# A change to a kernel

A Trainium2 kernel in Tile for eight cores. Each change is traced through the code before it is run; then its result is given, and at the end why.

## The inputs

From the reference program:

~~~python
kernel_name = 'mk_xattn_ffn_d2_seqx_r4_cdb3c2'
~~~

The reference program's inputs, by name, type and shape, before any split over the cores:

~~~text
x: bfloat16 [32, 128, 1024]
ctx_4096: bfloat16 [32, 128, 1024]
L0_ffn_W_base: bfloat16 [1024, 1024]
L0_ffn_b_base: bfloat16 [1024]
L0_ffn_W_router: bfloat16 [8, 1024]
L0_ffn_A_stack: bfloat16 [8, 16, 1024]
L0_ffn_B_stack: bfloat16 [8, 1024, 16]
L1_xattn_Wq: bfloat16 [128, 128]
L1_xattn_bq: bfloat16 [128]
L1_xattn_Wk: bfloat16 [128, 128]
L1_xattn_bk: bfloat16 [128]
L1_xattn_Wv: bfloat16 [128, 128]
L1_xattn_bv: bfloat16 [128]
L1_xattn_Wo: bfloat16 [128, 128]
L1_xattn_bo: bfloat16 [128]
L1_ffn_A: bfloat16 [4, 16, 1024]
L1_ffn_B: bfloat16 [4, 1024, 16]
L1_ffn_Wr: bfloat16 [4, 1024]
~~~

## The kernel

This version passes the check below.

~~~python
import numpy as np
import ml_dtypes
import concourse.bass as bass
import concourse.tile as tile
from concourse import mybir
from concourse.libnrt import PhysicalAddress, get_dma_mask_from_physical, logical_to_physical_core_id
F32 = mybir.dt.float32
BF = mybir.dt.bfloat16
ALU = mybir.AluOpType
ACT = mybir.ActivationFunctionType
AX = mybir.AxisListType
NB = 4
NBC = 2
NEG = -1.0e30
OFFSET = [0.0, 8.0, 28.0, 42.0]
def input_shard_spec():
    s = ("core_a", "core_b", "hbm")
    return {"x": (s, None, None), "ctx_4096": (s, None, None)}
def _dft_tables():
    l = np.arange(128)
    f, fi, h = np.arange(65), np.arange(1, 64), np.arange(64) + 0.5
    def c(ff):
        return np.cos(2 * np.pi * np.outer(ff, l) / 128)
    def s(ff):
        return -np.sin(2 * np.pi * np.outer(ff, l) / 128)
    def clamp(m):
        m = m.copy()
        m[:, 127] -= m.sum(1)
        return m
    w = np.full((65, 1), 2.0)
    w[0] = w[64] = 1.0
    g = np.vstack([w * c(f), 2 * s(fi)]) / 128
    go = 2 / 128 * np.vstack([c(h), s(h)])
    mb = np.vstack([c(f), c(fi)]).T
    mb[127, 0] += 128
    gc = g.copy()
    gc[0] = 0
    return [
        np.vstack([c(f), s(fi)]).T, np.vstack([s(f), c(fi)]).T,
        mb, np.vstack([s(f), -s(fi)]).T,
        clamp(np.vstack([c(h), c(h)])).T, clamp(np.vstack([s(h), -s(h)])).T,
        np.vstack([c(f), -s(fi)]).T, np.vstack([s(f), -c(fi)]).T,
        np.vstack([c(h), -s(h)]).T, np.vstack([s(h), -c(h)]).T,
        gc, 0.5 * g, 0.5 * go, np.eye(128),
    ]
def _tables():
    dft = np.concatenate(_dft_tables(), axis=1)
    p = np.arange(128)
    h, t = p // 16, p % 16
    sel = np.zeros((128, 16, 128))
    for i in range(16):
        sel[:, i, :] = (t[:, None] == i) & (h[:, None] == p[None, :] // 16)
    key = np.arange(32)
    mask = np.where((key[None] >= t[:, None]) & (key[None] <= t[:, None] + 15), 0.0, NEG)
    hm = ((h % 4)[:, None] == np.arange(4)[None]).astype(float)
    og = (p[:, None] // 32 == np.arange(4)[None]).astype(float)
    rest = np.concatenate([sel.reshape(128, -1), mask, hm, og], axis=1)
    return dft.astype(ml_dtypes.bfloat16), rest.astype(ml_dtypes.bfloat16)
def kernel(tc, ins, outs):
    nc = tc.nc
    out = outs[0]
    V, S, G, T = nc.vector, nc.scalar, nc.gpsimd, nc.tensor
    dft_np, rest_np = _tables()
    dft_d = nc.inline_tensor(dft_np, name="dft_tab")
    rest_d = nc.inline_tensor(rest_np, name="rest_tab")
    zero_d = nc.inline_tensor(np.zeros((128, 8192), ml_dtypes.bfloat16), name="zero_tab")
    from contextlib import ExitStack
    es = ExitStack()
    with es:
        cst = es.enter_context(tc.tile_pool(name="cst", bufs=1))
        psA_pool = es.enter_context(tc.tile_pool(name="psA", bufs=3, space=bass.MemoryType.PSUM))
        psB_pool = es.enter_context(tc.tile_pool(name="psB", bufs=2, space=bass.MemoryType.PSUM))
        sm = es.enter_context(tc.tile_pool(name="sm", bufs=3))
        def psA():
            return psA_pool.tile([128, 1024], F32, name="psA", tag="psA")
        def psB():
            return psB_pool.tile([128, 512], F32, name="psB", tag="psB")
        def psBb():
            return psB_pool.tile([128, 1024], BF, name="psBb", tag="psB")
        xs, cs = [], []
        dft = cst.tile([128, 14 * 128], BF, name="dft")
        rest = cst.tile([128, 2088], BF, name="rest")
        for b in range(NB):
            xb = cst.tile([128, 1024], BF, name=f"x{b}")
            cb = cst.tile([128, 1040], BF, name=f"c{b}")
            xs.append(xb)
            cs.append(cb)
        nc.sync.dma_start(out=xs[0][:], in_=ins["x"][0])
        nc.sync.dma_start(out=dft[:], in_=dft_d[:])
        nc.sync.dma_start(out=cs[0][:, 8:1032], in_=ins["ctx_4096"][0])
        nc.sync.dma_start(out=xs[1][:], in_=ins["x"][1])
        nc.sync.dma_start(out=cs[1][:, 8:1032], in_=ins["ctx_4096"][1])
        for b in range(NB):
            G.memset(cs[b][:, 0:8], 0.0)
            G.memset(cs[b][:, 1032:1040], 0.0)
        MA, MC, MB, MD, MBo, MDo, ME, MF, MEo, MFo, MG, MGe, MGo, ID = [
            dft[:, i * 128:(i + 1) * 128] for i in range(14)]
        NS = 2
        kps = [cst.tile([128, 1040], BF, name=f"kp{i}") for i in range(NS)]
        ptbd = [cst.tile([128, 16, 4, 128], BF, name=f"ptbd{i}") for i in range(NS)]
        vz = [cst.tile([128, 16, 8, 32], BF, name=f"vz{i}") for i in range(NS)]
        for i in range(NS):
            G.memset(kps[i][:, 0:8], 0.0)
            G.memset(kps[i][:, 1032:1040], 0.0)
        sums = {}
        recv = [nc.dram_tensor(f"recv_buf{b}", [8, 128, 1024], BF) for b in range(NB)]
        bqko = cst.tile([128, 4], BF, name="bqko")
        brow = cst.tile([1, 1024], BF, name="brow")
        bvraw = cst.tile([1, 128], BF, name="bvraw")
        ones = cst.tile([1, 128], BF, name="ones")
        mhalf = cst.tile([128, 1], F32, name="mhalf")
        V.memset(mhalf[:], -0.5)
        A0T = cst.tile([128, 8, 136], BF, name="A0T")
        WbT = cst.tile([128, 8, 1024], BF, name="WbT")
        B0T = cst.tile([128, 1024], BF, name="B0T")
        A1T = cst.tile([128, 8, 68], BF, name="A1T")
        B1T = cst.tile([64, 1024], BF, name="B1T")
        wT = cst.tile([128, 4, 128], BF, name="wT")
        bia = cst.tile([128, 3], F32, name="bia")
        vedge = cst.tile([1, 2, 4, 32], BF, name="vedge")
        hmf = cst.tile([128, 4], F32, name="hmf")
        wk = es.enter_context(tc.tile_pool(name="wk", bufs=2))
        A0raw = wk.tile([128, 1024], BF, name="A0raw", tag="q")
        A1raw = wk.tile([68, 1024], BF, name="A1raw", tag="q")
        W0raw = wk.tile([8, 1024], BF, name="W0raw", tag="P")
        B0raw = wk.tile([128, 8, 8, 16], BF, name="B0raw", tag="rex")
        B1raw = wk.tile([128, 8, 4, 16], BF, name="B1raw", tag="rex")
        wqkvo = wk.tile([128, 4, 128], BF, name="wqkvo", tag="o")
        Wbraw = ptbd[1][:].rearrange("p a b c -> p (a b c)").rearrange("p (n d) -> p n d", n=8)
        nc.sync.dma_start(out=A0raw[:], in_=ins["L0_ffn_A_stack"].rearrange("e r d -> (e r) d"))
        nc.sync.dma_start(out=W0raw[:], in_=ins["L0_ffn_W_router"][:, :])
        nc.sync.dma_start(out=Wbraw, in_=ins["L0_ffn_W_base"].rearrange("(n p) d -> p n d", p=128))
        nc.sync.dma_start(out=brow[:], in_=ins["L0_ffn_b_base"].rearrange("(a d) -> a d", a=1))
        for e in range(8):
            nc.sync.dma_start(out=B0raw[:, :, e, :], in_=ins["L0_ffn_B_stack"][e].rearrange("(n p) r -> p n r", p=128))
        nc.sync.dma_start(out=xs[2][:], in_=ins["x"][2])
        nc.sync.dma_start(out=cs[2][:, 8:1032], in_=ins["ctx_4096"][2])
        nc.sync.dma_start(out=rest[:], in_=rest_d[:])
        for i, n in enumerate(["q", "k", "v", "o"]):
            nc.sync.dma_start(out=wqkvo[:, i, :], in_=ins["L1_xattn_W" + n][:, :])
        for i, n in enumerate(["q", "k", "o", "v"]):
            nc.sync.dma_start(out=bqko[:, i:i + 1], in_=ins["L1_xattn_b" + n].rearrange("(d a) -> d a", a=1))
        nc.sync.dma_start(out=bvraw[:], in_=ins["L1_xattn_bv"].rearrange("(a d) -> a d", a=1))
        nc.sync.dma_start(out=A1raw[0:64, :], in_=ins["L1_ffn_A"].rearrange("e r d -> (e r) d"))
        nc.sync.dma_start(out=A1raw[64:68, :], in_=ins["L1_ffn_Wr"][:, :])
        for e in range(4):
            nc.sync.dma_start(out=B1raw[:, :, e, :], in_=ins["L1_ffn_B"][e].rearrange("(n p) r -> p n r", p=128))
        nc.sync.dma_start(out=xs[3][:], in_=ins["x"][3])
        nc.sync.dma_start(out=cs[3][:, 8:1032], in_=ins["ctx_4096"][3])
        def windows(t):
            a = t[:, 0:1024]
            return bass.AP(a.tensor, a.offset, [list(a.ap[0]), [16, 64], [1, 32]])
        V.memset(ones[:], 1.0)
        V.memset(vedge[:], 0.0)
        V.memset(vedge[:, 0, 0, 0:8], -1.0)
        V.memset(vedge[:, 1, 3, 24:32], -1.0)
        sel = rest[:, 0:2048].rearrange("p (t c) -> p t c", t=16)
        mask = rest[:, 2048:2080]
        og = rest[:, 2084:2088]
        def tr(ps, src, m):
            T.transpose(ps, src, ID[:m, :m])
        def weights():
            yield 1.0
            pst = psBb()
            for n in range(8):
                tr(pst[:, n * 128:(n + 1) * 128], A0raw[:, n * 128:(n + 1) * 128], 128)
            S.copy(A0T[:, :, 0:128], pst[:].rearrange("p (n c) -> p n c", n=8))
            yield 1.0
            pst = psBb()
            for n in range(8):
                tr(pst[:, n * 8:(n + 1) * 8], W0raw[:, n * 128:(n + 1) * 128], 8)
            S.copy(A0T[:, :, 128:136], pst[:, 0:64].rearrange("p (n c) -> p n c", n=8))
            for d in range(8):
                yield 1.0
                pst = psBb()
                for n in range(8):
                    tr(pst[:, n * 128:(n + 1) * 128], Wbraw[:, n, d * 128:(d + 1) * 128], 128)
                S.copy(WbT[:, d, :], pst[:])
            yield 1.0
            pst = psBb()
            for n in range(8):
                tr(pst[:, n * 128:(n + 1) * 128], B0raw[:, n, :, :].rearrange("p e r -> p (e r)"), 128)
            S.copy(B0T[:], pst[:])
            for i in range(NS):
                nc.sync.dma_start(out=vz[i][:].rearrange("p a b c -> p (a b c)"), in_=zero_d[:, 0:4096])
                nc.sync.dma_start(out=ptbd[i][:].rearrange("p a b c -> p (a b c)"), in_=zero_d[:, :])
            yield 1.0
            pst = psBb()
            for n in range(4):
                tr(pst[:, n * 128:(n + 1) * 128], wqkvo[:, n, :], 128)
            S.copy(wT[:], pst[:, 0:512].rearrange("p (n c) -> p n c", n=4))
            S.mul(bia[:, 0:1], bqko[:, 0:1], 0.25)
            S.copy(bia[:, 1:2], bqko[:, 1:2])
            V.tensor_copy(hmf[:], rest[:, 2080:2084])
            pso = psB()
            T.matmul(pso[:, 0:1], wT[:, 3, :], bqko[:, 3:4], start=True, stop=False)
            T.matmul(pso[:, 0:1], ID, bqko[:, 2:3], start=False, stop=True)
            V.tensor_copy(bia[:, 2:3], pso[:, 0:1])
            yield 1.0
            cm = sm.tile([128, 1], F32, name="cm")
            V.tensor_reduce(cm[0:68, :], A1raw[:], AX.X, ALU.add)
            V.tensor_scalar(cm[0:68, :], cm[0:68, :], 1.0 / 1024, None, ALU.mult)
            V.tensor_scalar(A1raw[:], A1raw[:], cm[0:68, 0:1], None, ALU.subtract)
            pst = psBb()
            for n in range(8):
                tr(pst[:, n * 68:(n + 1) * 68], A1raw[:, n * 128:(n + 1) * 128], 68)
            S.copy(A1T[:], pst[:, 0:544].rearrange("p (n c) -> p n c", n=8))
            yield 1.0
            pst = psBb()
            for n in range(8):
                tr(pst[0:64, n * 128:(n + 1) * 128], B1raw[:, n, :, :].rearrange("p e r -> p (e r)"), 128)
            S.copy(B1T[:], pst[0:64, :])
        def mm2(ps, lhsT, rhs, start, stop):
            for j in range(2):
                T.matmul(ps[:, j * 512:(j + 1) * 512], lhsT, rhs[:, j * 512:(j + 1) * 512], start=start, stop=stop)
        def layernorm(src, dst):
            st = sm.tile([128, 2, 6], F32, name="st")
            mv = sm.tile([128, 2], F32, name="mv")
            rs = sm.tile([128, 1], F32, name="rs")
            for j in range(2):
                V.bn_stats(out=st[:, j, :], in_=src[:, j * 512:(j + 1) * 512])
            V.bn_aggr(out=mv[:], in_=st[:])
            G.tensor_scalar(rs[:], mv[:, 1:2], 1e-5, None, ALU.add)
            G.tensor_tensor(rs[:], rs[:], mhalf[:], ALU.pow)
            V.tensor_scalar(dst, src, mv[:, 0:1], rs[:, 0:1], ALU.subtract, ALU.mult)
        def pool_stats(src, sx):
            sq = wk.tile([128, 1024], BF, name="sq", tag="xn")
            s2 = sm.tile([128, 1], F32, name="s2")
            mv = sm.tile([128, 1], F32, name="mv1")
            t = sm.tile([128, 1], F32, name="t1")
            rs = sm.tile([128, 1], F32, name="rs")
            S.activation(sq[:], src, ACT.Square, accum_out=s2[:])
            G.tensor_scalar(mv[:], sx, 1.0 / 1024, None, ALU.mult)
            G.tensor_scalar(t[:], mv[:], mv[:, 0:1], 1e-5, ALU.mult, ALU.subtract)
            G.tensor_scalar(t[:], s2[:], 1.0 / 1024, t[:, 0:1], ALU.mult, ALU.subtract)
            G.tensor_tensor(rs[:], t[:], mhalf[:], ALU.pow)
            return mv, rs
        def l0_attn(b):
            x, c = xs[b], cs[b][:, 8:1032]
            xn = wk.tile([128, 1024], BF, name="xn")
            layernorm(x[:], xn[:])
            yield 3.5
            sp = []
            for m in (MB, MD, MBo, MDo):
                p = psA()
                mm2(p, m, c, True, True)
                t = wk.tile([128, 1024], BF, name=f"sp{len(sp)}")
                S.copy(t[:], p[:])
                sp.append(t)
                yield 1.1
            Bt, Dt, Bo, Do = sp
            pr = []
            for m, t in ((MA, Bt), (MC, Dt)):
                p = psA()
                mm2(p, m, xn, True, True)
                q = wk.tile([128, 1024], BF, name=f"pr{len(pr)}", tag=f"pw{len(pr)}")
                V.tensor_tensor(q[:], p[:], t[:], ALU.mult)
                pr.append(q)
                yield 1.4
            cor = psA()
            for k in range(8):
                sl = slice(k * 128, (k + 1) * 128)
                T.matmul(cor[:, sl], pr[0][:, sl], MG, start=True, stop=False)
                T.matmul(cor[:, sl], pr[1][:, sl], MG, start=False, stop=True)
            top = sm.tile([128, 8, 8], F32, name="top")
            cr = wk.tile([128, 8, 128], F32, name="cr", bufs=1)
            v9 = sm.tile([128, 8], F32, name="v9")
            nv1 = sm.tile([128, 8], F32, name="nv1")
            ssum = sm.tile([128, 8], F32, name="ssum")
            rsum = sm.tile([128, 8], F32, name="rsum")
            e = wk.tile([128, 8, 128], BF, name="e", bufs=1)
            cs_ = wk.tile([128, 8, 128], F32, name="corS", bufs=1)
            S.copy(cs_[:], cor[:].rearrange("p (k t) -> p k t", k=8))
            w = wk.tile([128, 8, 128], BF, name="w")
            for k in range(8):
                V.max(out=top[:, k, :], in_=cs_[:, k, :])
            V.tensor_scalar(nv1[:], top[:, :, 0], -1.0, None, ALU.mult)
            yield 3.2
            for k in range(8):
                S.activation(e[:, k, :], cs_[:, k, :], ACT.Exp, bias=nv1[:, k:k + 1])
                V.match_replace(out=cr[:, k, :], in_to_replace=top[:, k, :], in_values=cs_[:, k, :], imm_value=-3.0e38)
            yield 2.0
            V.tensor_reduce(v9[:], cr[:], AX.X, ALU.max)
            for k in range(8):
                V.scalar_tensor_tensor(w[:, k, :], cs_[:, k, :], v9[:, k:k + 1], e[:, k, :], ALU.is_ge, ALU.mult, accum_out=ssum[:, k:k + 1])
            V.reciprocal(rsum[:], ssum[:])
            yield 3.5
            G.tensor_tensor(w[:], w[:], rsum[:].unsqueeze(2).broadcast_to([128, 8, 128]), ALU.mult)
            pt = psBb()
            for k in range(8):
                tr(pt[:, k * 128:(k + 1) * 128], w[:, k, :], 128)
            wt = wk.tile([128, 1024], BF, name="wt", tag="w")
            S.copy(wt[:], pt[:])
            yield 4.0
            prs = []
            for m, t in ((ME, Bt), (MF, Dt), (MEo, Bo), (MFo, Do)):
                p = psA()
                mm2(p, m, wt, True, True)
                q = wk.tile([128, 1024], BF, name=f"pw{len(prs)}")
                V.tensor_tensor(q[:], p[:], t[:], ALU.mult)
                prs.append(q)
                yield 1.2
            p = psA()
            for i in (3, 2, 1, 0):
                mm2(p, (MGe, MGe, MGo, MGo)[i], prs[i], i == 3, False)
            mm2(p, ID, x, False, True)
            S.copy(x[:], p[:])
            yield 4.0
        def transpose_x(xn):
            pt = psBb()
            for k in range(8):
                tr(pt[:, k * 128:(k + 1) * 128], xn[:, k * 128:(k + 1) * 128], 128)
            xT = wk.tile([128, 8, 128], BF, name="xT")
            S.copy(xT[:], pt[:].rearrange("p (n c) -> p n c", n=8))
            return xT
        def moe_gate(hl, E, scale, rs=None):
            nh = E * 16
            hs = sm.tile([128, nh + 8], F32, name=f"hs{E}")
            if E < 8:
                G.memset(hs[:, nh + E:nh + 8], NEG)
            S.copy(hs[:, 0:nh + E], hl[:, 0:nh + E])
            lg = hs[:, nh:nh + 8]
            t8 = sm.tile([128, 8], F32, name="t8")
            V.max(out=t8[:], in_=lg)
            nm = sm.tile([128, 1], F32, name="nm")
            ex = sm.tile([128, 8], F32, name="ex")
            if rs is None:
                V.tensor_scalar(nm[:], t8[:, 0:1], -1.0, None, ALU.mult)
                S.activation(ex[:], lg, ACT.Exp, bias=nm[:, 0:1])
            else:
                V.tensor_scalar(nm[:], t8[:, 0:1], rs[:, 0:1], -1.0, ALU.mult, ALU.mult)
                S.activation(ex[:], lg, ACT.Exp, bias=nm[:, 0:1], scale=rs[:, 0:1])
            g = sm.tile([128, 8], F32, name="g")
            gs = sm.tile([128, 1], F32, name="gs")
            V.scalar_tensor_tensor(g[:], lg, t8[:, 1:2], ex[:], ALU.is_ge, ALU.mult, accum_out=gs[:])
            gr = sm.tile([128, 1], F32, name="gr")
            V.reciprocal(gr[:], gs[:])
            if rs is not None:
                V.tensor_scalar(gr[:], gr[:], rs[:, 0:1], None, ALU.mult)
            V.tensor_scalar(g[:], g[:], gr[:, 0:1], scale, ALU.mult, ALU.mult)
            h = sm.tile([128, E, 16], BF, name=f"h{E}")
            V.tensor_tensor(h[:], hs[:, 0:nh].rearrange("p (e r) -> p e r", e=E), g[:, 0:E].unsqueeze(2).broadcast_to([128, E, 16]), ALU.mult)
            pt = psBb()
            tr(pt[0:nh, 0:128], h[:].rearrange("p e r -> p (e r)"), 128)
            hT = sm.tile([nh, 128], BF, name=f"hT{E}")
            V.tensor_copy(hT[:], pt[0:nh, 0:128])
            return hT
        def l0_ffn(b, x1):
            xn = wk.tile([128, 1024], BF, name="xn")
            layernorm(x1[:], xn[:])
            yield 3.5
            xT = transpose_x(xn)
            yield 1.8
            hl = psB()
            for k in range(8):
                T.matmul(hl[:, 0:136], xT[:, k, :], A0T[:, k, :], start=(k == 0), stop=(k == 7))
            hT = moe_gate(hl, 8, 2.0)
            yield 4.5
            p = psA()
            for k in range(8):
                mm2(p, xT[:, k, :], WbT[:, k, :], k == 0, False)
            mm2(p, ID, x1, False, False)
            mm2(p, ones[:], brow, False, False)
            mm2(p, hT[:], B0T, False, True)
            sx = sm.tile([128, 1], F32, name="sx", bufs=8)
            S.activation(x1[:], p[:], ACT.Identity, accum_out=sx[:])
            sums[b] = sx
            yield 5.5
        def l1_attn(b, x2):
            cpad = cs[b]
            vzb, ptb = vz[b % NS], ptbd[b % NS]
            kp = kps[b % NS]
            p = psA()
            mm2(p, wT[:, 1, :], cpad[:, 8:1032], True, True)
            S.activation(kp[:, 8:1032], p[:], ACT.Identity, bias=bia[:, 1:2])
            cw = wk.tile([128, 64, 32], BF, name="cw", tag="P")
            G.tensor_copy(cw[:], windows(cpad))
            yield 1.5
            for g in range(2):
                pv = psA()
                for i in range(8):
                    tl = g * 8 + i
                    o = pv[:, i * 128:(i + 1) * 128]
                    lh = cw[:, tl * 4:tl * 4 + 4, :].rearrange("p n k -> p (n k)")
                    edge = tl in (0, 15)
                    T.matmul(o, lh, wT[:, 2, :], start=True, stop=not edge)
                    if edge:
                        T.matmul(o, vedge[:, tl // 15].rearrange("p n k -> p (n k)"), bvraw[:], start=False, stop=True)
                pvr = pv[:].rearrange("p (i h two d) -> p i h two d", i=8, two=2, d=16)
                for par in range(2):
                    S.copy(vzb[:, g * 8:(g + 1) * 8, par::2, par * 16:par * 16 + 16], pvr[:, :, :, par, :])
                yield 2.0
            xn = wk.tile([128, 1024], BF, name="xn")
            mv, rs = pool_stats(x2[:], sums[b][:])
            V.tensor_scalar(xn[:], x2[:], mv[:, 0:1], rs[:, 0:1], ALU.subtract, ALU.mult)
            yield 3.5
            p = psA()
            mm2(p, wT[:, 0, :], xn, True, True)
            q = wk.tile([128, 1024], BF, name="q")
            S.activation(q[:], p[:], ACT.Identity, bias=bia[:, 0:1], scale=0.25)
            qb = wk.tile([128, 64, 4, 16], BF, name="qb")
            for h in range(4):
                V.tensor_scalar(qb[:, :, h, :], q[:].rearrange("p (n t) -> p n t", t=16), hmf[:, h:h + 1], None, ALU.mult)
            yield 3.5
            def qkblock(bl, hh):
                r = slice(64 * hh, 64 * hh + 64)
                return qb[r, bl, :, :].rearrange("p h t -> p (h t)"), kp[r, bl * 16:bl * 16 + 32]
            nm = sm.tile([128, 64], BF, name="nmx")
            E = wk.tile([128, 64, 32], BF, name="E", tag="P")
            for hf in range(2):
                p = psA()
                for j in range(2):
                    for n in range(16):
                        for hh in range(2):
                            qq, kk = qkblock(hf * 32 + j * 16 + n, hh)
                            T.matmul(p[64 * hh:64 * hh + 64, j * 512 + n * 32:j * 512 + n * 32 + 32], qq, kk, start=(n == 0), stop=False, skip_group_check=True)
                    T.matmul(p[:, j * 512:(j + 1) * 512], ID, mask.unsqueeze(1).broadcast_to([128, 16, 32]), start=False, stop=False, skip_group_check=True)
                V.tensor_reduce(nm[:, hf * 32:hf * 32 + 32], p[:].rearrange("p (n k) -> p n k", k=32), AX.X, ALU.max, negate=True)
                for j in range(2):
                    o = hf * 32 + j * 16
                    T.matmul(p[:, j * 512:(j + 1) * 512], ID, nm[:, o:o + 16].unsqueeze(2).broadcast_to([128, 16, 32]), start=False, stop=True, skip_group_check=True)
                S.activation(E[:, hf * 32:hf * 32 + 32, :], p[:].rearrange("p (n k) -> p n k", k=32), ACT.Exp)
                yield 4.0
            P = wk.tile([128, 16, 128], BF, name="P", tag="PT", bufs=1)
            for hf in range(2):
                pt = psBb()
                for i in range(8):
                    tl = hf * 8 + i
                    tr(pt[:, i * 128:(i + 1) * 128], E[:, tl * 4:tl * 4 + 4, :].rearrange("p n k -> p (n k)"), 128)
                tls = slice(hf * 8, hf * 8 + 8)
                S.copy(P[:, tls, :], pt[:].rearrange("p (i c) -> p i c", i=8))
                for g in range(4):
                    r = slice(32 * g, 32 * g + 32)
                    (V if g < 3 else G).tensor_copy(ptb[r, tls, g, :], P[r, tls, :])
                yield 1.5
            ss = sm.tile([128, 64], F32, name="ss")
            rsb = sm.tile([128, 64], BF, name="rsb")
            pss = psB()
            for tl in range(16):
                T.matmul(pss[:, tl * 4:tl * 4 + 4], P[:, tl, :], og, start=True, stop=True)
            V.reciprocal(ss[:], pss[:, 0:64])
            G.tensor_copy(rsb[:], ss[:])
            yield 3.0
            pe = psA()
            for t in range(16):
                T.matmul(pe[:, t * 64:(t + 1) * 64], sel[:, t, :], rsb[:], start=True, stop=True)
            rex = wk.tile([128, 64, 16], BF, name="rex")
            S.copy(rex[:], pe[:].rearrange("p (t n) -> p n t", t=16))
            yield 2.0
            pa = psA()
            for tl in range(16):
                for h in range(8):
                    T.matmul(pa[32 * (h // 2):32 * (h // 2) + 32, tl * 64:(tl + 1) * 64], vzb[:, tl, h, :], ptb[:, tl, :, h * 16:(h + 1) * 16],
                             start=(h % 2 == 0), stop=(h % 2 == 1), skip_group_check=True)
            at = wk.tile([128, 1024], BF, name="at", tag="q")
            V.tensor_tensor(at[:], pa[:], rex[:].rearrange("p n t -> p (n t)"), ALU.mult)
            yield 5.5
            p = psA()
            mm2(p, wT[:, 3, :], at, True, False)
            mm2(p, ID, x2, False, True)
            sx = sm.tile([128, 1], F32, name="sx", bufs=8)
            S.activation(x2[:], p[:], ACT.Identity, bias=bia[:, 2:3], accum_out=sx[:])
            sums[b] = sx
            yield 3.0
        def l1_ffn(b, x3, os):
            mv, rs = pool_stats(x3[:], sums[b][:])
            xT = transpose_x(x3)
            yield 2.0
            hl = psB()
            for k in range(8):
                T.matmul(hl[:, 0:68], xT[:, k, :], A1T[:, k, :], start=(k == 0), stop=(k == 7))
            hT = moe_gate(hl, 4, 4.0, rs)
            yield 4.5
            p = psA()
            mm2(p, hT[:], B1T, True, False)
            mm2(p, ID, x3, False, True)
            o = wk.tile([128, 1024], BF, name="o")
            S.copy(o[:], p[:])
            os[b] = o
            yield 2.0
        def route(arm, rank):
            src = arm.logical - arm.logical % 8 + rank
            me = logical_to_physical_core_id(src, arm.node_id_4, trn_type="TRN2")
            to = logical_to_physical_core_id(src - rank, arm.node_id_4, trn_type="TRN2")
            return PhysicalAddress.from_phys(to), get_dma_mask_from_physical(me, to)
        outv = out.rearrange("(r b) l d -> b r l d", b=NB)
        with tc.collective(replica_groups=[list(range(8))], shared_outs=[r[:] for r in recv], sems=6) as cc:
            os = {}
            finished = [False] * NB
            def batch(b):
                yield from l0_attn(b)
                yield from l0_ffn(b, xs[b])
                while b >= NS and not finished[b - NS]:
                    yield 1.0
                yield from l1_attn(b, xs[b])
                finished[b] = True
                yield from l1_ffn(b, xs[b], os)
                if b < NBC:
                    inc = cc.remote_dma_broadcast_einops(recv[b][:], os[b][:], remote_sem=cc.sems[b], repeat="R p f -> S R p f")
                    cc.wait_inc(cc.sems[b], inc, acquire=[recv[b][:]])
            live = [[OFFSET[b], b, batch(b)] for b in range(NB)]
            live.append([9.0, NB, weights()])
            while live:
                cur = min(live, key=lambda v: (v[0], v[1]))
                step = next(cur[2], None)
                if step is None:
                    live.remove(cur)
                else:
                    cur[0] += step
            pieces = [(2, 0, 64), (2, 64, 128), (3, 0, 64), (3, 64, 128)]
            for arm in tc.SwitchCoreId([mybir.EngineType.Pool, mybir.EngineType.SP], n=256):
                rank = arm.logical % 8
                if rank == 0:
                    total = sum(bin(route(arm, r)[1]).count("1") for r in range(1, 8))
                    for b in range(NBC):
                        nc.sync.dma_start(out=outv[b], in_=recv[b][:])
                    for k, (b, lo, hi) in enumerate(pieces):
                        if lo == 0:
                            nc.sync.dma_start(out=out[b], in_=os[b][:])
                        cc.wait_inc(cc.sems[NBC + k], total, acquire=[recv[b][:, lo:hi, :]])
                        nc.sync.dma_start(out=outv[b, 1:8, lo:hi, :], in_=recv[b][1:8, lo:hi, :])
                else:
                    dst, msk = route(arm, rank)
                    for k, (b, lo, hi) in enumerate(pieces):
                        cc.remote_dma(recv[b][rank, lo:hi, :], os[b][lo:hi, :], remote_sem=cc.sems[NBC + k], pid=dst.pnc, routing_id=dst.rid, dma_engine_mask=msk)
~~~

## The check

Each version is built for the chip and then run in the instruction-level simulator with its race detector on. The run must end, and the outputs must be finite and agree with the reference within bounds. A version can fail by a data race, a semaphore race, a deadlock, NaN or inf, wrong values, a read of memory that it has not written, or a refusal by the build. The simulator fills memory that was never written with NaN and refuses most reads of bytes that still belong to an earlier tile. Tile gives a tile its slot at its first write; tiles of one tag take their slots in the order in which the code first writes them, while other ready work may be reordered; a deadlock over slots is found when the kernel is built.

## Change 1, to the kernel above

~~~diff
--- before.py
+++ after.py
@@ -12,7 +12,7 @@
 NB = 4
 NBC = 2
 NEG = -1.0e30
-OFFSET = [0.0, 8.0, 28.0, 42.0]
+START = [0.0, 2.0, 20.0, 35.0]
 def input_shard_spec():
     s = ("core_a", "core_b", "hbm")
     return {"x": (s, None, None), "ctx_4096": (s, None, None)}
@@ -56,6 +56,69 @@
     og = (p[:, None] // 32 == np.arange(4)[None]).astype(float)
     rest = np.concatenate([sel.reshape(128, -1), mask, hm, og], axis=1)
     return dft.astype(ml_dtypes.bfloat16), rest.astype(ml_dtypes.bfloat16)
+GATE = [("P", 0.5), ("A", 0.2), ("D", 0.3), ("A", 0.3), ("D", 0.9), ("P", 0.1), ("D", 0.15)]
+STEPS = (
+    [([], [("D", 1.3), ("G", 0.9), ("D", 0.5)])]
+    + [([], [("P", 0.5), ("A", 0.9)])] * 4
+    + [([0, 1], [("P", 0.5), ("D", 1.15)]), ([0, 2], [("P", 0.5), ("D", 1.15)])]
+    + [([5, 6], [("P", 1.0), ("A", 0.9), ("D", 1.7)]), ([7], [("A", 1.0), ("D", 1.6), ("A", 1.4)]), ([8], [("D", 3.4)])]
+    + [([9], [("G", 1.85), ("P", 0.6), ("A", 0.9)])]
+    + [([10], [("P", 0.5), ("D", 1.15)])] * 4
+    + [([11, 12, 13, 14], [("P", 2.1), ("A", 0.9)])]
+    + [([15], [("D", 1.3), ("G", 0.9), ("D", 0.5)]), ([16], [("P", 0.5), ("A", 0.9)]), ([17], GATE), ([17], [("P", 5.0), ("A", 1.0)])]
+    + [([], [("P", 0.5), ("A", 1.0), ("G", 1.8)]), ([20], [("P", 0.9), ("A", 1.0)]), ([20], [("P", 0.9), ("A", 1.0)])]
+    + [([18, 19], [("A", 0.9), ("G", 1.4), ("D", 0.5)]), ([23], [("P", 0.5), ("A", 1.0), ("D", 1.6)])]
+    + [([24, 20], [("P", 1.8), ("D", 1.15), ("P", 0.5), ("A", 0.9)])] * 2
+    + [([25], [("P", 0.6), ("A", 0.9), ("D", 1.0)]), ([26], [("P", 0.6), ("A", 0.9), ("D", 1.0)])]
+    + [([28], [("P", 0.4), ("D", 0.2), ("G", 0.2)]), ([29], [("P", 0.6), ("A", 0.9)]), ([28, 22], [("P", 3.8), ("D", 1.15)])]
+    + [([30, 31], [("P", 1.0), ("A", 1.0)])]
+    + [([32], [("P", 0.6), ("A", 1.8)]), ([33], GATE), ([34], [("P", 1.0), ("A", 0.9)])]
+)
+LOCKS = {7: (9, "cor"), 27: (31, "pt")}
+def _order(nw):
+    free = dict.fromkeys("PADG", 0.0)
+    ends = [[] for _ in range(NB)]
+    held = {}
+    wt, wn, last = 9.0, 0, [0.0] * NB
+    seq = []
+    while True:
+        best = None
+        for b in range(NB):
+            k = len(ends[b])
+            if k == len(STEPS):
+                continue
+            if k == 20 and b >= 2 and len(ends[b - 2]) < 33:
+                continue
+            if k in LOCKS and held.get(LOCKS[k][1]) not in (None, b):
+                continue
+            t = max([START[b], last[b]] + [ends[b][d] for d in STEPS[k][0]])
+            t = max(t, free[STEPS[k][1][0][0]])
+            if best is None or (t, b) < best[:2]:
+                best = (t, b, k)
+        if wn < nw:
+            t = max(wt, free["P"])
+            if best is None or t < best[0]:
+                seq.append(NB)
+                wn += 1
+                free["P"] = t + 0.6
+                free["A"] = max(free["A"], t + 0.8) + 0.9
+                wt = t + 1.2
+                continue
+        if best is None:
+            return seq
+        t, b, k = best
+        if k in LOCKS:
+            held[LOCKS[k][1]] = b
+        last[b] = t
+        for e, d in STEPS[k][1]:
+            t = max(t, free[e]) + d
+            free[e] = t
+            t += 0.2
+        ends[b].append(t)
+        for a, (z, name) in LOCKS.items():
+            if k == z:
+                held[name] = None
+        seq.append(b)
 def kernel(tc, ins, outs):
     nc = tc.nc
     out = outs[0]
@@ -486,27 +549,20 @@
         outv = out.rearrange("(r b) l d -> b r l d", b=NB)
         with tc.collective(replica_groups=[list(range(8))], shared_outs=[r[:] for r in recv], sems=6) as cc:
             os = {}
-            finished = [False] * NB
             def batch(b):
                 yield from l0_attn(b)
                 yield from l0_ffn(b, xs[b])
-                while b >= NS and not finished[b - NS]:
-                    yield 1.0
                 yield from l1_attn(b, xs[b])
-                finished[b] = True
                 yield from l1_ffn(b, xs[b], os)
                 if b < NBC:
                     inc = cc.remote_dma_broadcast_einops(recv[b][:], os[b][:], remote_sem=cc.sems[b], repeat="R p f -> S R p f")
                     cc.wait_inc(cc.sems[b], inc, acquire=[recv[b][:]])
-            live = [[OFFSET[b], b, batch(b)] for b in range(NB)]
-            live.append([9.0, NB, weights()])
-            while live:
-                cur = min(live, key=lambda v: (v[0], v[1]))
-                step = next(cur[2], None)
-                if step is None:
-                    live.remove(cur)
-                else:
-                    cur[0] += step
+            gens = [batch(b) for b in range(NB)] + [weights()]
+            for st in _order(24):
+                next(gens[st], None)
+            for g in gens:
+                for _ in g:
+                    pass
             pieces = [(2, 0, 64), (2, 64, 128), (3, 0, 64), (3, 64, 128)]
             for arm in tc.SwitchCoreId([mybir.EngineType.Pool, mybir.EngineType.SP], n=256):
                 rank = arm.logical % 8
~~~

### Trace

1. The hunks in order.
 - `OFFSET` becomes `START = [0, 2, 20, 35]`: start times for the emission order.
 - `GATE`, `STEPS`, `LOCKS` and `_order` are added: a host-side model that returns a list of generator indices. Locks: step 7 until step 9 ("cor"), step 27 until step 31 ("pt").
 - In `kernel`, `finished` and the loop over `live` go. `gens` is stepped in the order of `_order(24)`, then drained. No tile shape, tag, `bufs`, semaphore or operand changes. What changes is the order in which tags psA (3 slots), psB (2) and the wk tags (2) are first written.

2. Does the table match the yields? `l0_attn` yields 1+4+2+3+1+4+1 = 16 times (steps 0–15), `l0_ffn` 4 (16–19), `l1_attn` 1+2+1+1+2+2+1+1+1+1 = 13 (20–32), `l1_ffn` 3 (33–35). `STEPS` has 1+4+2+3+1+4+1+4+3+2+2+2+3+1+3 = 36 entries. The counts agree. `weights()` yields 14 times and needs 15 calls; 24 are given, and `next(gens[st], None)` absorbs the rest.

3. The removed `while b >= NS and not finished[b - NS]` protected `vz`, `ptbd` and `kps`, which are shared by b and b-2. Its replacement is `if k == 20 and b >= 2 and len(ends[b - 2]) < 33: continue`. Length 33 means step 32 has been emitted, which is where `finished[b] = True` stood. This closes.

4. The single-buffer tiles: `corS` is first written in step 7, `cr` and `e` in step 8, and all are last read in step 9; the "cor" lock spans exactly that. `P` (tag PT, bufs=1) is written in 27 and 28 and last read in 29; the "pt" lock spans more. Both close.

5. Tiles with two buffers and no lock: `sp0`..`sp3` are written in steps 1–4. `Bt` is last read in step 11, `Dt` in 12, `Bo` in 13 and `Do` in 14. They are four separate tags of two slots (`name=f"sp{len(sp)}"`), and all four are live together in one batch. Question: can batch 2 reach steps 1–4 while batches 0 and 1 are both before step 11? `_order` has no lock for this, so it is run by hand.

6. Batch 0, k0 at t=0: D 1.3, G 2.4, D 3.1, end 3.3. k1..k4 start at 0, 0.5, 1.0, 1.5, leaving P=2.0, A=4.3. Batch 1, k0 at 3.1 (D is free at 3.1): D=6.2, end 6.4. Batch 1, k1 at 3.1: P=3.6, A=5.2. Batch 0, k5 at 3.6 leaves P=4.1, D=7.35. Batch 0, k6 at 4.1 leaves P=4.6, D=8.5, end 8.7. Batch 1, k2..k4 at 4.6, 5.1, 5.6: P=6.1, A=8.0. Batch 1, k5 at 6.4 and k6 at 6.9: P=7.4, D=10.8, end 11.0.

7. Batch 0, k7 at 8.7: P=9.7, A=10.8, D=12.7, end 12.9, and `held["cor"]` = 0. Batch 1 now stands at k=7 and is skipped by the lock until batch 0 emits step 9. Batch 0, k8 begins with engine "A", so its time is max(12.9, free["A"]).

8. The weights come in between. Call 1 at 9.7: P=10.3, A=11.7, wt=10.9. Call 2 at 10.9: A=12.6. Call 3 at 12.1: A = 12.9+0.9 = 13.8, wt=13.3. Batch 0, k8 is now at 13.8, but the weights candidate is 13.3 and wins. Call 4 leaves A=15.0, wt=14.5; 14.5 wins again. From call 3 on, a call at t leaves A = t+1.7 and wt = t+1.2, so the next call always precedes k8 by 0.5. Calls 5 to 9 are at 14.5, 15.7, 16.9, 18.1, 19.3. After call 9: P=19.9, A=21.0, wt=20.5.

9. Batch 2 becomes eligible at 20: D is free (12.7), so k0 is taken at 20.0, before the weights (20.5) and batch 0, k8 (21.0). Batch 2, k1 has no dependencies and is taken at 20.0 with P=20.5. k2 ties with the weights at 20.5, and `t < best[0]` is false, so batch 2 goes. k3 at 21.0 and k4 at 21.5 go the same way. The emission thus contains batch 2's steps 1–4 while batch 0 stands before step 8 and batch 1 before step 7. The question of step 5 is answered yes.

10. The slots at that point. `sp0`: batch 0 and batch 1 hold both slots, and likewise for `sp1`, `sp2`, `sp3`. Batch 2's step 1 runs `p = psA()`, `mm2(p, m, c, True, True)`, then `S.copy(t[:], p[:])`. The copy is the first write of the third `sp0` tile, which waits until batch 0's `Bt` is released, i.e. after step 11's `V.tensor_tensor(q[:], p[:], t[:], ALU.mult)`. Until the copy runs, its psA tile stays held. Steps 2 and 3 hold a psA tile each in the same way, for `sp1` and `sp2`.

11. psA has `bufs=3`. The earlier psA tiles (batches 0 and 1, steps 1–6, and batch 0's `cor`) are all evacuated by work already emitted. Batch 2's steps 1, 2 and 3 then take the three slots, and step 4's psA tile is next in line. Batch 0's step 11 also begins with `p = psA()`, emitted later, so its first write stands behind batch 2's step 4 in the tag's order. Step 11 needs a psA slot, which needs batch 2's copy, which needs an `sp0` slot, which needs step 11. Batch 1 offers no way out: its `cor = psA()` in step 7 stands behind the same tiles. Reordering other ready work cannot break this, as the tag's order is fixed.

12. Could the old order meet this? With `OFFSET` 28, batch 2's first `sp` was emitted at 31.5. Batch 0's steps 11–14 were emitted at 23.4 to 27.0, so batch 0's slots were free. The spacing was what prevented the cycle, and `_order` does not replace it.

13. The remaining places. Weights before use: they outrun batch 0, so all 15 effective calls precede its step 18, and the zero DMAs to `vz` and `ptbd` precede steps 21 and 27. The xn slots of batches 0 and 1 are last read in step 6, already emitted, so batch 2's layernorm can proceed. The broadcasts of batches 0 and 1 now run in the drain; both `o` tiles would stay live until then while batches 2 and 3 write tag "o" at step 35. `S.copy(o[:], p[:])` of batch 2 would then wait on a broadcast emitted later. That broadcast depends on nothing of batch 2 in the printed lines; how the library treats it is not shown, and the verdict does not need it.

14. Weighing: the order computed by `_order` is deterministic, and the cycle psA → sp0 → psA holds on every schedule allowed by the slot rule. It is met when the kernel is built, before any value is computed. No data hazard or illegal operand precedes it. The forecast is a deadlock over slots: batch 2's step 1–4 PSUM tiles against `sp0`..`sp3` held by batches 0 and 1.

Verdict before the run: it deadlocks (chance of passing: 4 in 100).

### Result

The version deadlocked.

~~~text
concourse.bass_interp.DeadlockException: Deadlock detected!
Tile hs4_3056 (needed by I-3057, InstMemset from kernel.py::383) is waiting for a slot of tag 'hs4' (without tag= or offset=, a tile's tag is its name) of pool 'sm' (bufs=3); all of that tag's slots are held by hs4_1631, hs4_2534, hs4_2624.
Tile sp0_411 (needed by I-412, InstTensorCopy from kernel.py::311) is waiting for a slot of tag 'sp0' (without tag= or offset=, a tile's tag is its name) of pool 'wk' (bufs=2); all of that tag's slots are held by sp0_215, sp0_245.
Tile sp1_416 (needed by I-417, InstTensorCopy from kernel.py::311) is waiting for a slot of tag 'sp1' (without tag= or offset=, a tile's tag is its name) of pool 'wk' (bufs=2); all of that tag's slots are held by sp1_220, sp1_260.
Tile psA_423 (needed by I-424, InstMatmult from kernel.py::278) is waiting for a slot of tag 'psA' (without tag= or offset=, a tile's tag is its name) of pool 'psA' (bufs=3); all of that tag's slots are held by psA_408, psA_413, psA_418.
Tile sp2_421 (needed by I-422, InstTensorCopy from kernel.py::311) is waiting for a slot of tag 'sp2' (without tag= or offset=, a tile's tag is its name) of pool 'wk' (bufs=2); all of that tag's slots are held by sp2_225, sp2_265.
If the tiles on a line above must be live at the same time, raise bufs= for their tag or give some of them another tag.
Core 0, ins I-425, InstMatmult from kernel.py::278 deadlocked waiting for instruction I-424, InstMatmult from kernel.py::278 to start in instruction I-425
Core 0, ins I-427, InstTensorCopy from kernel.py::311 deadlocked waiting for instruction I-425, InstMatmult from kernel.py::278 to complete in instruction I-427
Core 0, ins I-427, InstTensorCopy from kernel.py::311 deadlocked waiting for instruction I-424, InstMatmult from kernel.py::278 to complete in instruction I-427
Core 0, ins I-449, InstMatmult from kernel.py::278 deadlocked waiting for instruction I-424, InstMatmult from kernel.py::278 to start in instruction I-449
[cut]
~~~

## Trying a fix

Steps 9 to 11 found it: `sp0_411`, `sp1_416` and `sp2_421` wait behind batches 0 and 1, while `psA_408`, `psA_413`, `psA_418` block `psA_423`. `hs4_3056` likely follows. A repair must bound live batches in `_order`, including the `xn` and `xT` tags and step 13's `o` tiles.

~~~diff
--- before.py
+++ after.py
@@ -76,4 +76,5 @@
 )
 LOCKS = {7: (9, "cor"), 27: (31, "pt")}
+SHARED = [((0, 16, 23, 33), (1, 2, 3, 4, 5, 6, 17, 24)), ((17, 33), (18, 19, 34))]
 def _order(nw):
     free = dict.fromkeys("PADG", 0.0)
@@ -87,4 +88,10 @@
             k = len(ends[b])
             if k == len(STEPS):
+                continue
+            if k == 0 and b >= 2 and len(ends[b - 2]) < 16:
+                continue
+            if any(k in first and sum(len(e) in live for e in ends) >= 2 for first, live in SHARED):
+                continue
+            if k == len(STEPS) - 1 and b >= NBC and min(len(e) for e in ends[:NBC]) < len(STEPS):
                 continue
             if k == 20 and b >= 2 and len(ends[b - 2]) < 33:
@@ -120,4 +127,6 @@
                 held[name] = None
         seq.append(b)
+        if k == len(STEPS) - 1:
+            seq.append(b)
 def kernel(tc, ins, outs):
     nc = tc.nc
~~~

Batch b now starts only after batch b-2 has emitted step 15, so at most two batches hold `sp0` to `sp3` and `pw0` to `pw3`. `SHARED` bounds `xn` and `xT`, and each broadcast follows its step 35. Every gate waits on steps that can proceed, so `_order` finishes. All weights still precede step 8 of batch 0. A tag that the count overlooked is the remaining risk; no tile grows. Chance of passing: 88 in 100.

The patched version passed the check.

The run confirms that the patched order builds and computes right, though not on a chip. The patch cures the fault but orders more than it needs: even batch 2's step 0 waits for batch 0's step 15, so `START[2]` and `START[3]` no longer decide. The `SHARED`, step 35 and broadcast hunks were not tested alone, so the run does not show that a repair must bound `xn`, `xT` and `o`. Nor must a repair bound the live batches: the message also names more `bufs` or another tag. Lowering `_order(24)` to the 15 calls that `weights()` needs would not cure the fault, since batch 2 gets in front of batch 0's step 8 right after call 9.

## Why change 1 failed

The slot rule decides the case: a tile gets its slot at its first write, and the tiles of one tag are first written in the order of the code, which here is the order from `_order`. Before the change no lock protected the `sp` tags. The spacing in `OFFSET` did, with the loop over `live`, in which the weights could not delay a batch.

On a chip. The build stops while the instructions are being ordered, so no program exists and nothing reaches a chip.

The trace in hindsight. The cause was the right one. Steps 6 to 11 decided it: a recount gives the same values, with batch 0's step 8 at 21.0, after call 9, against batch 2's start at 20.0.

Step 3 is slightly off: "Length 33 means step 32 has been emitted, which is where `finished[b] = True` stood". The assignment ran on the following call, at the start of step 33. The guard still covers steps 20–32.

Step 13 left open whether tag `o` stalls while the broadcasts wait for the drain. The patched version moves each broadcast to just after its step 35, so no run shown answers that. The trace did not foresee the `hs4` line: step 1 lists only the psA, psB and wk tags as reordered, and leaves out the tags of pool `sm` (bufs=3), whose order of first writes changes too.

To carry over. When a change reorders how interleaved batches are emitted, replay the new order by hand and count, for every tag, how many batches have written a tile whose last reader is not yet emitted. Compare that with `bufs`, above all where a PSUM tile is released only by the copy that needs the slot. A count above `bufs` is a deadlock only if the work that would free a slot itself waits, directly or through other work, for the tile that lacks one.
